# A change to a kernel

A Trainium2 kernel in raw Bass for eight cores. Each change is traced through the code before it is run; then its result is given, and at the end why.

## The inputs

From the reference program:

~~~python
kernel_name = 'mk_prb_d1_jaxref_4096_1995b4'
~~~

The reference program's inputs, by name, type and shape, before any split over the cores:

~~~text
L0_attn_x: float32 [1, 8192, 4096]
L0_attn_Wq: float32 [4096, 4096]
L0_attn_bq: float32 [4096]
L0_attn_Wk: float32 [4096, 4096]
L0_attn_bk: float32 [4096]
L0_attn_Wv: float32 [4096, 4096]
L0_attn_bv: float32 [4096]
L0_attn_bias_weight: float32 [16, 3]
L0_ffn_weight: float32 [4096, 4096]
~~~

## The kernel

This version passes the check below. Parts that the changes do not touch are left out, as marked.

~~~python
import contextlib
import math
import numpy as np
import ml_dtypes
import concourse.bass as bass
import concourse.mybir as mybir
F32 = mybir.dt.float32
BF16 = mybir.dt.bfloat16
A = mybir.AluOpType
AX = mybir.AxisListType.X
ACT = mybir.ActivationFunctionType
BF = ml_dtypes.bfloat16
L = 8192
DM = 4096
FS = 512
HD = 256
NM = 16
KCH = 32
NG = 8
NS = 16
MCN = 64
EPS = 1e-5
MAGIC = 12582912.0
KB = 1024
LA = 2
WSLOT = 12
TM = 3
def _build_tables():
# ... lines 29 to 32 left out
    C = np.zeros((n, n, n), dtype=np.float32)
# ... lines 34 to 49 left out
def host_constants():
    C, rev, met = _build_tables()
    biv = C[:, :, [4, 5, 6]]
    scale = 1.0 / math.sqrt(HD)
    bivf = np.ascontiguousarray(biv.transpose(2, 0, 1).reshape(3, 64)).astype(np.float32)
    rconst = np.tile(np.repeat(rev, 8)[None, :], (2, 1)).astype(np.float32)
    dconst = np.tile((scale * np.diag(rev * met)).reshape(1, 64), (2, 1)).astype(np.float32)
    return dict(bivf=bivf, rconst=rconst, dconst=dconst)
def build():
    nc = bass.Bass("TRN2", target_bir_lowering=False)
    d_x = nc.dram_tensor("x", [L, DM], F32, kind="ExternalInput").ap()
    d_xf = nc.dram_tensor("xf", [32, 4, 128, 2048], F32, kind="ExternalInput").ap()
    d_id = nc.dram_tensor("ident", [128, 128], BF16, kind="ExternalInput").ap()
    d_xsl = nc.dram_tensor("xsl", [L, FS], F32, kind="ExternalInput").ap()
    d_wq = nc.dram_tensor("wq", [NG, 128, 4, 512], F32, kind="ExternalInput").ap()
    d_wk = nc.dram_tensor("wk", [NG, 128, 4, FS], F32, kind="ExternalInput").ap()
    d_wv = nc.dram_tensor("wv", [NG, 128, 4, FS], F32, kind="ExternalInput").ap()
    d_wf = nc.dram_tensor("wf", [DM, DM], F32, kind="ExternalInput").ap()
    d_wfs = nc.dram_tensor("wfs", [NG, 128, 4, FS], F32, kind="ExternalInput").ap()
    d_bq = nc.dram_tensor("bq", [128, 4], F32, kind="ExternalInput").ap()
    d_bk = nc.dram_tensor("bk", [128, 4], F32, kind="ExternalInput").ap()
    d_bv = nc.dram_tensor("bv", [1, FS], F32, kind="ExternalInput").ap()
    d_bwT = nc.dram_tensor("bwT", [3, 2], F32, kind="ExternalInput").ap()
    d_bivf = nc.dram_tensor("bivf", [3, 64], F32, kind="ExternalInput").ap()
    d_rc = nc.dram_tensor("rconst", [2, 64], F32, kind="ExternalInput").ap()
    d_dc = nc.dram_tensor("dconst", [2, 64], F32, kind="ExternalInput").ap()
    d_out = nc.dram_tensor("out", [L, FS], F32, kind="ExternalOutput").ap()
    d_kscr = nc.dram_tensor("k_scr", [FS, L], BF16, kind="Internal").ap()
    d_qscr = nc.dram_tensor("q_scr", [FS, L], BF16, kind="Internal").ap()
    d_vscr = nc.dram_tensor("v_scr", [L, FS], BF16, kind="Internal").ap()
    d_rows = nc.dram_tensor("rows_scr", [3, L], F32, kind="Internal").ap()
    d_y0 = nc.dram_tensor("y0_scr", [L, HD], F32, kind="Internal").ap()
    ARENA_PP = 207 * KB + 512
    arena = nc.sbuf_tensor("arena", [128, ARENA_PP], mybir.dt.uint8).__enter__()
    base = nc.lookup_mloc(arena).addr
    def at(name, shape, dtype, off):
        end = off + int(np.prod(shape[1:])) * mybir.dt.size(dtype)
        assert end <= ARENA_PP, (name, end)
        return nc.alloc_sbuf_tensor_at(name, shape, dtype, offset=base + off)
    RA, RB, RC, RD, RE, RF = (0, 32 * KB, 64 * KB + 256, 96 * KB + 256, 128 * KB + 256, 160 * KB + 256)
    RG = RF + 32 * KB
# ... lines 91 to 94 left out
    V_res = at("Vres", [128, MCN, HD + 2], BF16, RB)
    wiT = at("wiT", [128, KCH, FS], BF16, RC)
    xn = [at(f"xn{i}", [128, KCH, 512], BF16, (RD, RE)[i]) for i in range(2)]
    wsum = [at(f"wsum{i}", [128, 16, 256], BF16, RD + 8 * KB * i) for i in range(3)]
    xa = [at(f"xa{i}", [128, 16, 128], BF16, RD + 24 * KB + 4 * KB * i) for i in range(10)]
    wqb = [at(f"wqb{i}", [128, 4, 512], BF16, RE + 4 * KB * i) for i in range(8)]
    wkl = [at(f"wkl{i}", [128, 2048], F32, (RE if i < 4 else RB - 32 * KB) + 8 * KB * i) for i in range(8)]
    ring = [at(f"ring{i}", [128, 2048], F32, RF + 8 * KB * i) for i in range(4)]
# ... lines 103 to 111 left out
    expS = [at(f"expS{i}", [128, 512], BF16, RF + 24 * KB + KB * i) for i in range(4)]
    q2 = [at(f"q2{i}", [128, 2, 512], BF16, RF + 28 * KB + 2 * KB * i) for i in range(2)]
    accs = at("accs", [128, 4, HD + 1], F32, RG + 4 * KB)
    xs = [at(f"xs{i}", [128, HD], F32, RE + 28 * KB + KB * i) for i in range(4)]
    yt = [at(f"yt{i}", [128, FS], F32, RF + 16 * KB + 2 * KB * i) for i in range(4)]
    _pk = [RG + 8 * KB + 256]
    def sb(n, s, d):
        off = _pk[0]
        t = at(n, s, d, off)
        _pk[0] = off + ((int(np.prod(s[1:])) * mybir.dt.size(d) + 31) // 32) * 32
        return t
# ... lines 123 to 129 left out
    tmpa = sb("tmpa", [128, 4], F32)
    tmpb = sb("tmpb", [128, 4], F32)
    tmpr = sb("tmpr", [128, 4], F32)
    nsx = sb("nsx", [128, 64], F32)
    assert _pk[0] <= RG + 12 * KB
    _pk[0] = RG + 12 * KB
    stat = sb("stat", [128, NM, 4, 4], F32)
    sx_all = sb("sx_all", [128, 64], F32)
# ... lines 138 to 161 left out
    pb = [es.enter_context(nc.psum_tensor(f"pb{i}", [128, 512], F32)) for i in range(8)]
# ... lines 163 to 165 left out
    def sem(name):
        return es.enter_context(nc.semaphore(name))
# ... lines 168 to 194 left out
    s_sr, s_ex, s_pv, s_ac, s_ae = sem("SCORE"), sem("EXP"), sem("PV"), sem("ACCDONE"), sem("ACCEV")
    s_l2 = [sem(f"L2LD{i}") for i in range(3)]
    s_t2 = sem("TILE2")
    s_xit = [sem(f"XITOK{h}") for h in range(2)]
    s_xs2 = sem("XISUMS")
    s_xs = [sem(f"XSLD{i}") for i in range(4)]
    s_xb, s_nrm = sem("XSBIAS"), sem("NORMALISED")
    s_yst = [sem(f"Y0ST{i}") for i in range(4)]
# ... lines 203 to 206 left out
    s_yb, s_y = sem("YBIAS"), sem("YFFN")
    s_ff = sem("FFNMM")
# ... lines 209 to 213 left out
    def units_of(m):
        if m < 4:
            return range(16 + 5 * (m - 2), 21 + 5 * (m - 2))
        return range(26 + 4 * (m - 4), min(30 + 4 * (m - 4), 4 * NM))
# ... lines 218 to 229 left out
    def ring_free(t):
        if t[0] == "tm":
            u = 4 * t[1] + t[2] // 2
            if t[1] >= TM:
                return (s_rg, ranged(u)) if early_range(t[1], t[2] // 2) else (s_bs, 2 * u + t[2] % 2 + 1)
            return (s_xnt[1], u + 1) if t[2] % 2 else (s_tg, 8 * u + 8)
        if t[0] == "fm":
            return s_xc, 8 * (t[1] - TM) + t[2] + 1
        if t[0] == "wq":
            return s_wqc, t[2] + 1
        return s_wvc, t[2] + 1
    def landed(t):
        if t[0] == "tm" and t[1] == 0 and t[2] >= 4:
            return s_tf[t[2] - 4], 16
        if t[0] in ("wq", "wv"):
            return (s_wql if t[0] == "wq" else s_wvl)[t[2]], 16
        n = pos[t]
        return s_ld[n % 4], 16 * (n // 4 + 1 - (3 if t[1] else 0))
    def tm_tile(m, g):
        if m == 0 and g >= 4:
            return first[g - 4], firstb[g - 4]
        n = pos["tm", m, g]
        return ring[n % 4], ringb[n % 4]
    def wq_tile(g):
        return first[g - 4] if g >= 4 else ring[pos["wq", 0, g] % 4]
    def early_range(m, lc):
        return m >= 7 and lc < 2
    def ranged(u):
        return sum(early_range(v // 4, v % 4) for v in range(u + 1))
    tiles2, nwf = [], 0
    for s in range(NS):
        per = [("tm", s, g) for g in range(8) if not early_range(s, g // 2)]
# ... lines 262 to 265 left out
        if s == WSLOT:
            per += [("wi", 0, g) for g in range(8)]
        if s > WSLOT:
            per += [("xi", 0, g) for g in range(4) if g // 2 == s - WSLOT - 1]
        tiles2.append(per)
    assert nwf == 64
    flat2 = [t for per in tiles2 for t in per]
    pos2 = {t: n for n, t in enumerate(flat2)}
    others = [t for t in flat2 if t[0] != "xi"]
    def ring2_free(t):
        if t[0] == "xi":
            return s_xit[1], 8 * t[1] + t[2] + 1
        return s_t2, others.index(t) + 1
    flat3 = [("xi", lt, g) for lt in range(NS) for g in range(8) if lt or g >= 4]
    pos3 = {t: n for n, t in enumerate(flat3)}
    products = dict(M1=("S1", "T1", ((0, 0, 1), (1, 1, 1))), M2=("S2", "B11", ((1, 0, 1), (1, 1, -1))),
                    M3=("A11", "T3", ((0, 1, 1), (1, 1, 1))), M4=("A22", "T4", ((0, 0, 1), (1, 0, 1))),
                    M5=("S5", "B22", ((0, 0, -1), (0, 1, 1))), M6=("S6", "T6", ((1, 1, 1),)),
                    M7=("S7", "T7", ((0, 0, 1),)))
    groups = ((("M5", "M1"), ("M2", "M7"), ("M3", "M4"), ("M6",)),
              (("M2", "M6"), ("M5", "M1"), ("M7", "M3"), ("M4",)))
    place = (dict(A11=0, A22=1, A12=2, S7=2, A21=3, S6=3, S5=4, S1=5, S2=6),
             dict(A11=7, A22=8, A12=9, S7=9, A21=4, S6=4, S5=5, S1=6, S2=2))
    ffn_at = {0: 0, 16: 1, 22: 2, 28: 3, 34: 4, 40: 5, 46: 6, 52: 7}
    def left(p, name):
        return xa[place[p][name]]
    def right(name):
        if name in ("T1", "T6", "T7"):
            return wsum[("T1", "T6", "T7").index(name)]
        a, b = dict(B11=(0, 0), T3=(0, 1), T4=(1, 0), B22=(1, 1))[name]
        return wiT[:, 16 * a:16 * a + 16, 256 * b:256 * b + 256]
    def norm_bank(m, j):
        return 7 if m == 1 else 6 + j % 2
    def tr_bank(m, t):
        return t_bank[m][t % len(t_bank[m])]
    def pv_done(i):
        s, mc = divmod(i, MCN)
        return (s_ac, 4 * (s + 1)) if mc == MCN - 1 else (s_pv, 63 * s + mc + 1)
    def xi_part(g):
        return g if g < 4 else (2, 3, 0, 1)[g - 4]
    def tile_src(t):
        kind, m, g = t
        if kind == "fm":
            return d_xf[2 * m + g % 2, g // 2]
        if kind == "xi":
            return d_xf[2 * m + g // 4, xi_part(g)]
        if kind == "tm":
            r = (4 * m + g // 2) * 128
            return d_x[r:r + 128, (g % 2) * 2048:(g % 2 + 1) * 2048]
        if kind == "wf":
            return d_wf[(g // 2) * 128:(g // 2 + 1) * 128, (g % 2) * 2048:(g % 2 + 1) * 2048]
        return {"wk": d_wk, "wv": d_wv, "wq": d_wq, "wi": d_wfs}[kind][g].rearrange("p a b -> p (a b)")
    def chunks(t, width):
        return t[:].rearrange("p (a b) -> p a b", b=width)
    def load(e, t):
        n = pos[t]
        if n >= 4:
            e.wait_ge(*ring_free(tiles[n - 4]))
        e.dma_start(out=ring[n % 4][:], in_=tile_src(t)).then_inc(landed(t)[0], 16)
    def sync_prog(e):
# ... lines 326 to 337 left out
        def k_chunk(h, c):
            e.dma_start(out=K_res[:, :, c * 1024:(c + 1) * 1024],
                        in_=d_kscr[h * HD:(h + 1) * HD, c * 1024:(c + 1) * 1024].rearrange(
                            "(a p) t -> p a t", p=128)).then_inc(s_kc[c], 16)
        def v_chunk(h, c):
            e.dma_start(out=V_res[:, 8 * c:8 * c + 8, 0:HD],
                        in_=d_vscr[c * 1024:(c + 1) * 1024, h * HD:(h + 1) * HD].rearrange(
                            "(a p) f -> p a f", p=128)).then_inc(s_vc[c], 16)
        def q_load(s):
            h, lt = divmod(s, NS)
            e.dma_start(out=q2[s % 2][:], in_=d_qscr[h * HD:(h + 1) * HD, lt * 512:(lt + 1) * 512].rearrange(
                "(a p) t -> p a t", p=128)).then_inc(s_q2[s % 2], 16)
# ... lines 350 to 366 left out
        for s in range(NS):
# ... lines 368 to 370 left out
            for k, t in enumerate(tiles2[s]):
                n = pos2[t]
                if n >= 3:
                    e.wait_ge(*ring2_free(flat2[n - 3]))
                e.dma_start(out=ring[n % 3][:], in_=tile_src(t)).then_inc(s_l2[n % 3], 16)
                if k == 1:
                    for lc in range(4):
                        r = s * 512 + lc * 128
                        if s >= 1:
                            e.wait_ge(s_yst[lc], 16 * s)
                        else:
                            e.wait_ge(s_pg, 12 * NM)
                        e.dma_start(out=xs[lc][:], in_=d_xsl[r:r + 128, 0:HD]).then_inc(s_xs[lc], 16)
        for c in range(8):
            i = 15 * MCN + 8 * c + 7
# ... lines 386 to 389 left out
        def y_load(lt, lc):
            r = lt * 512 + lc * 128
            if lt:
                e.wait_ge(s_out[lc], 16 * lt)
            e.wait_ge(s_yst[lc], 16 * (lt + 1))
            e.dma_start(out=yt[lc][:, 0:HD], in_=d_y0[r:r + 128, :]).then_inc(s_yl[lc], 16)
            e.dma_start(out=yt[lc][:, HD:FS], in_=d_xsl[r:r + 128, HD:FS]).then_inc(s_yl[lc], 16)
        def load3(t):
            n = pos3[t]
            if n >= 2:
                e.wait_ge(*ring2_free(flat3[n - 2]))
            e.dma_start(out=ring[n % 2][:], in_=tile_src(t)).then_inc(s_l3[n % 2], 16)
        e.wait_ge(s_t2, len(others))
        e.wait_ge(s_xit[1], 4)
        for s in range(NS, 2 * NS):
            lt = s - NS
            e.wait_ge(s_sr, MCN * s)
            if s + 1 < 2 * NS:
                q_load(s + 1)
            todo = [("xi", lt, g) for g in range(4, 8)] + [("xi", lt + 1, g) for g in range(4) if lt + 1 < NS]
            load3(todo[0])
            load3(todo[1])
            for lc in range(4):
                y_load(lt, lc)
            for t in todo[2:]:
                load3(t)
        for lc in range(4):
            e.wait_ge(s_out[lc], 16 * NS)
    def vector_prog(e):
        nv = [0]
        def then_self(inst):
            nv[0] += 1
            inst.then_inc(s_vself, 1)
        def wait_self():
            e.wait_ge(s_vself, nv[0])
# ... lines 425 to 427 left out
        def bilinear():
            e.wait_ge(s_cst, 16 * 7)
            e.wait_ge(s_amm, 1)
            then_self(e.tensor_mul(out=c_A[:], in0=pb[7][0:2, 0:64], in1=c_rc[:]))
            wait_self()
            then_self(e.tensor_add(out=c_A[:], in0=c_A[:], in1=c_dc[:]))
            then_self(e.tensor_copy(out=bqTb[:], in_=bqT[:]))
            wait_self()
            e.tensor_copy(out=c_Abf[:], in_=c_A[:]).then_inc(s_abf, 1)
        def range_half(src, g, last):
            then_self(e.reduce_max(out=mx2[:, g % 2, g // 2:g // 2 + 1], in_=src, axis=AX))
            e.tensor_reduce(out=mn2[:, g % 2, g // 2:g // 2 + 1], in_=src, axis=AX, op=A.min).then_inc(last, 1)
        def moments(m, lc):
# ... lines 441 to 443 left out
            for h in range(2):
                e.wait_ge(*landed(("tm", m, 2 * lc + h)))
                src = tm_tile(m, 2 * lc + h)[0]
                for i in range(4):
# ... lines 448 to 451 left out
                    else:
                        inst.then_inc(s_bs, 1)
            wait_self()
            e.wait_ge(s_bs, 2 * u + 2)
# ... lines 456 to 458 left out
        def means(m, lc):
            u = 4 * m + lc
            e.wait_ge(s_mv, u + 1)
            e.tensor_copy(out=stat[:, m, 1, lc:lc + 1], in_=st_mv[:, u % 8, 0:1]).then_inc(s_mean, 1)
        def rstds(m, lc):
            u = 4 * m + lc
            e.wait_ge(s_sd, u + 1)
            e.reciprocal(out=stat[:, m, 0, lc:lc + 1], in_=st_sd[:, u % 8:u % 8 + 1]).then_inc(s_rs, 1)
# ... lines 467 to 497 left out
        def norm_sum(m, j):
            e.wait_ge(s_sq, 8 * m + 2 * j + 2)
            if 4 * m + j >= 2:
                e.wait_ge(s_nm, 4 * m + j - 1)
            e.tensor_tensor(out=sqs[j % 2][:], in0=sq[0][:], in1=sq[1][:], op=A.add).then_inc(s_sqs, 1)
        def norm_max(m, j):
            e.wait_ge(s_nm, 4 * m + j + 1)
            e.reduce_max(out=nmx[:, j, m:m + 1], in_=pb[norm_bank(m, j)][:], axis=AX).then_inc(s_nr, 1)
        def centre(m, g):
            t = ring[pos["fm", m, g] % 4]
            p, part = g % 2, g // 2
            e.wait_ge(*landed(("fm", m, g)))
            if g == 0:
                e.wait_ge(s_bcm, 16 * (m - TM + 1))
                e.wait_ge(s_pg, 12 * (m - 1))
            e.tensor_tensor(out=xn[m % 2][:, 8 * part:8 * part + 8, 256 * p:256 * p + 256],
                            in0=chunks(t, 256), in1=bc[:, 1:2, 256 * p:256 * p + 256].broadcast_to([128, 8, 256]),
                            op=A.subtract).then_inc(s_xc, 1)
        def scale(m, r):
            n = 12 * m + r
            if r == 0:
                e.wait_ge(s_bcr, 16 * (m - TM + 1))
            e.wait_ge(s_pg, n + 1)
            e.tensor_tensor(out=pb[n % 6][:], in0=pb[n % 6][:], in1=bc[:, 0, :], op=A.mult).then_inc(s_sc, 1)
        def unit_stats(u):
            moments(u // 4, u % 4)
            means(u // 4, u % 4)
            spread(u // 4, u % 4)
        for lc in range(4):
# ... lines 527 to 529 left out
        def wq_cast(g):
            e.wait_ge(*landed(("wq", 0, g)))
            if g == 0:
                e.wait_ge(s_wkc, 8)
            e.tensor_copy(out=wqb[g][:], in_=chunks(wq_tile(g), 512)).then_inc(s_wqc, 1)
        def fold_evict(k):
            e.wait_ge(s_fold, k + 1)
            e.tensor_copy(out=wqT[:, k, :], in_=pb[f_bank[k % 4]][:]).then_inc(s_fev[1], 1)
# ... lines 538 to 552 left out
        for lc in range(4):
# ... lines 554 to 569 left out
        for lc in range(4):
# ... lines 571 to 595 left out
        then_self(e.reduce_max(out=nqk[:, 0:1], in_=nmx[:, 0:2, :].rearrange("p a b -> p (a b)"), axis=AX))
        e.reduce_max(out=nqk[:, 1:2], in_=nmx[:, 2:4, :].rearrange("p a b -> p (a b)"), axis=AX).then_inc(s_nq, 1)
        e.wait_ge(s_nsq, 1)
        then_self(e.tensor_mul(out=eb[:], in0=nsr[:, 0:1], in1=nsr[:, 1:2]))
# ... lines 600 to 602 left out
        def normalise(s):
            h, lt = divmod(s, NS)
            for lc in range(4):
                e.wait_ge(s_ae, 4 * s + lc + 1)
                then_self(e.reciprocal(out=rec[:, lc:lc + 1], in_=accs[:, lc, HD:HD + 1]))
            for lc in range(4):
                dst = xs[lc][:] if h == 0 else yt[lc][:, HD:FS]
                if lc == 0:
                    wait_self()
                e.wait_ge(*((s_xb, 4 * lt + lc + 1) if h == 0 else (s_y, 8 * (lt + 1))))
                e.scalar_tensor_tensor(out=dst, in0=accs[:, lc, 0:HD], scalar=rec[:, lc:lc + 1], in1=dst,
                                       op0=A.mult, op1=A.add).then_inc(s_nrm, 1)
        def stats2_end(s):
            wait_self()
            mean, rstd = stat[:, s, 1, :], stat[:, s, 0, :]
            hi, lo = stat[:, s, 2, :], stat[:, s, 3, :]
            cols = slice(4 * s, 4 * s + 4)
            late = slice(2, 4) if early_range(s, 0) else slice(0, 4)
            then_self(e.tensor_max(out=hi[:, late], in0=mx2[:, 0, late], in1=mx2[:, 1, late]))
            then_self(e.tensor_tensor(out=lo[:, late], in0=mn2[:, 0, late], in1=mn2[:, 1, late], op=A.min))
            wait_self()
            then_self(e.tensor_sub(out=tmpa[:], in0=hi, in1=mean))
            then_self(e.tensor_sub(out=tmpb[:], in0=mean, in1=lo))
            wait_self()
            then_self(e.tensor_max(out=tmpa[:], in0=tmpa[:], in1=tmpb[:]))
            wait_self()
            then_self(e.tensor_mul(out=tmpa[:], in0=tmpa[:], in1=rstd))
            wait_self()
            then_self(e.tensor_scalar(out=sx_all[:, cols], in0=tmpa[:], scalar1=1.0 / 127.0, scalar2=1e-8,
                                      op0=A.mult, op1=A.max))
            wait_self()
            then_self(e.reciprocal(out=tmpr[:], in_=sx_all[:, cols]))
            wait_self()
            e.tensor_mul(out=rmul[:, cols], in0=tmpr[:], in1=rstd).then_inc(s_rm, 1)
        def weight_mean():
            e.wait_ge(*ring2_free(("wf", 0, 63)))
            e.reduce_sum(out=wft[:], in_=wfp[:], axis=AX).then_inc(s_wfs, 1)
        def weight_scale():
            e.wait_ge(s_wfm, 1)
            then_self(e.tensor_scalar_mul(out=s_wcol[:], in0=pb[7][:, 0:1], scalar1=1.0 / (DM * DM)))
            wait_self()
            then_self(e.tensor_scalar_add(out=r_wcol[:], in0=s_wcol[:], scalar1=1e-8))
            wait_self()
            then_self(e.reciprocal(out=r_wcol[:], in_=r_wcol[:]))
            wait_self()
        def wi_group(t, g):
            then_self(e.tensor_scalar(out=t, in0=t, scalar1=r_wcol[:], scalar2=1.0,
                                      op0=A.mult, op1=A.min))
            wait_self()
            then_self(e.tensor_scalar(out=t, in0=t, scalar1=-1.0, scalar2=MAGIC, op0=A.max, op1=A.add))
            wait_self()
            e.tensor_scalar(out=wiT[:, 4 * g:4 * g + 4, :], in0=t, scalar1=MAGIC, scalar2=None,
                            op0=A.subtract).then_inc(s_t2, 1)
        def wi_sums():
            e.wait_ge(*ring2_free(("wi", 0, 7)))
            b11, b12, b21, b22 = right("B11"), right("T3"), right("T4"), right("B22")
            then_self(e.tensor_tensor(out=right("T1")[:], in0=b11, in1=b22, op=A.add))
            then_self(e.tensor_tensor(out=right("T6")[:], in0=b11, in1=b12, op=A.add))
            then_self(e.tensor_tensor(out=right("T7")[:], in0=b21, in1=b22, op=A.add))
            wait_self()
            then_self(e.tensor_tensor(out=b12, in0=b12, in1=b22, op=A.subtract))
            then_self(e.tensor_tensor(out=b21, in0=b21, in1=b11, op=A.subtract))
            wait_self()
        def xi_sums(lt, p):
            for q in range(2):
                e.wait_ge(s_xit[q], 8 * lt + 4 * p + 4)
            a11, a12, a21, a22 = (left(p, n) for n in ("A11", "A12", "A21", "A22"))
            done = 8 * lt + 1 if p else 8 * (lt - 1) + 5
            if p or lt:
                e.wait_ge(s_ff, done)
            then_self(e.tensor_tensor(out=left(p, "S5")[:], in0=a11[:], in1=a12[:], op=A.add))
            if p or lt:
                e.wait_ge(s_ff, done + 1)
            then_self(e.tensor_tensor(out=left(p, "S1")[:], in0=a11[:], in1=a22[:], op=A.add))
            then_self(e.tensor_tensor(out=left(p, "S2")[:], in0=a21[:], in1=a22[:], op=A.add))
            wait_self()
            then_self(e.tensor_tensor(out=a12[:], in0=a12[:], in1=a22[:], op=A.subtract))
            then_self(e.tensor_tensor(out=a21[:], in0=a21[:], in1=a11[:], op=A.subtract))
            wait_self()
            e.engine_nop().then_inc(s_xs2, 1)
        def xi_tile(t, lt, g):
            p, part = g // 4, xi_part(g)
            h = part // 2
            e.wait_ge(s_bc2, 16 * (lt + 1))
            x_ = chunks(t, 256)
            cols = slice(256 * p, 256 * p + 256)
            then_self(e.tensor_tensor(out=x_, in0=x_, in1=bc[:, 0:1, cols].broadcast_to([128, 8, 256]), op=A.subtract))
            wait_self()
            then_self(e.tensor_tensor(out=x_, in0=x_, in1=bc[:, 1:2, cols].broadcast_to([128, 8, 256]), op=A.mult))
            wait_self()
            if p == 0 and lt:
                e.wait_ge(s_ff, 8 * (lt - 1) + (5 if h else 4))
            elif p == 1:
                if lt or h == 0:
                    e.wait_ge(s_ff, 8 * lt if h else 8 * lt + 1)
                if lt == 0 and h:
                    for c in range(4):
                        e.wait_ge(s_yst[c], 16 * NS)
            for q in range(2):
                buf = left(p, "A" + "12"[q] + "12"[h])
                e.tensor_scalar(out=buf[:, 8 * (part % 2):8 * (part % 2) + 8, :], in0=x_[:, :, 128 * q:128 * q + 128],
                                scalar1=MAGIC, scalar2=MAGIC, op0=A.add, op1=A.subtract).then_inc(s_xit[q], 1)
        for s in range(NS):
            if s == WSLOT:
                weight_scale()
            for k, t in enumerate(tiles2[s]):
# ... lines 709 to 722 left out
                if t == ("tm", s, 7):
                    e.wait_ge(*ring2_free(t))
                    stats2_end(s)
                if t == ("wf", 0, 63):
                    weight_mean()
                if t == ("wi", 0, 7):
                    wi_sums()
            if s == NS - 1:
                xi_sums(0, 0)
        wait_self()
        then_self(e.tensor_scalar_mul(out=sx_all[:], in0=sx_all[:], scalar1=s_wcol[:]))
        wait_self()
        then_self(e.tensor_scalar_mul(out=nsx[:], in0=sx_all[:], scalar1=-1.0))
        wait_self()
        def xi_next(lt, g):
            n = pos3["xi", lt, g]
            e.wait_ge(s_l3[n % 2], 16 * (n // 2 + 1))
            xi_tile(ring[n % 2], lt, g)
        def ffn_out(lt, i):
            n = 8 * lt + i
            p = i // 4
            e.wait_ge(s_ff, n + 1)
            e.wait_ge(s_yb, 4 * lt + 2 * p + 2)
            if n:
                e.wait_ge(s_y, n)
            parts = [(c, t) for c, name in enumerate(groups[p][i % 4]) for t in products[name][2]]
            for c, (tok, half, sign) in parts:
                lc = 2 * p + tok
                dst = yt[lc][:, half * HD:(half + 1) * HD]
                col = 4 * lt + lc
                wait_self()
                inst = e.scalar_tensor_tensor(out=dst, in0=pb[7][:, c * HD:(c + 1) * HD],
                                              scalar=(sx_all if sign > 0 else nsx)[:, col:col + 1], in1=dst,
                                              op0=A.mult, op1=A.add)
                if (c, (tok, half, sign)) == parts[-1]:
                    inst.then_inc(s_y, 1)
                else:
                    then_self(inst)
        for lt in range(NS):
            normalise(NS + lt - 1)
            for p in range(2):
                nxt = (lt, 1) if p == 0 else (lt + 1, 0)
                more = nxt[0] < NS
                for i in range(4):
                    if more and i < 2:
                        xi_next(nxt[0], 4 * nxt[1] + 2 * i)
                        xi_next(nxt[0], 4 * nxt[1] + 2 * i + 1)
                    if more and i == 2:
                        xi_sums(*nxt)
                    ffn_out(lt, 4 * p + i)
        normalise(2 * NS - 1)
    def scalar_prog(e):
        def std(m, lc):
            u = 4 * m + lc
            e.wait_ge(s_mv, u + 1)
            if u >= 8:
                e.wait_ge(s_rs, u - 7)
            e.activation(out=st_sd[:, u % 8:u % 8 + 1], in_=st_mv[:, u % 8, 1:2], func=ACT.Sqrt, bias=c_eps[:]).then_inc(s_sd, 1)
        def evict(m, r):
# ... lines 782 to 808 left out
            else:
                dst = d_vscr[m * 512 + (r - 8) * 128:m * 512 + (r - 7) * 128, :]
            e.dma_start(out=dst, in_=ob[sl][:]).then_inc(s_ob[sl], 16)
        def wk_cast(g):
            e.wait_ge(s_wkl[g], 16)
            if g == 7:
                e.wait_ge(s_tdma, 16 * 32)
            e.copy(out=wkT[:, 4 * g:4 * g + 4, :], in_=chunks(wkl[g], 512)).then_inc(s_wkc, 1)
        def tr_evict(m, lc):
            for q in range(8):
                t = 8 * (4 * m + lc) + q
                e.wait_ge(s_tg, t + 1)
                e.copy(out=xn[m % 2][:, 4 * q:4 * q + 4, lc * 128:(lc + 1) * 128],
                       in_=pb[tr_bank(m, t)][:].rearrange("p (a b) -> p a b", b=128)).then_inc(s_te, 1)
        for lc in range(4):
            std(0, lc)
# ... lines 825 to 829 left out
        e.wait_ge(s_bqm, 1)
        e.copy(out=bqe[:], in_=pb[7][:, 0:4]).then_inc(s_bqe, 1)
        for k in range(0, 32, 2):
            e.wait_ge(s_fold, k + 1)
# ... lines 834 to 845 left out
        for lc in range(4):
# ... lines 847 to 852 left out
        for lc in range(4):
# ... lines 854 to 869 left out
        def acc_evict(s):
            for lc in range(4):
                e.wait_ge(s_ac, 4 * s + lc + 1)
                if s:
                    e.wait_ge(s_nrm, 4 * (s - 1) + lc + 1)
                else:
                    e.wait_ge(s_ob[lc], 16 * 48)
                e.copy(out=accs[:, lc, :], in_=pb[lc][:, 0:HD + 1]).then_inc(s_ae, 1)
# ... lines 878 to 886 left out
    def tensor_prog(e):
        e.wait_ge(s_cst, 16 * 7)
        e.matmul(pb[7][0:2, 0:64], c_bwT[:], c_bivf[:], start=True, stop=True).then_inc(s_amm, 1)
        def bias_mm():
            e.wait_ge(s_tdma, 16 * 32)
            e.wait_ge(s_abf, 1)
            for j in range(4):
                inst = e.matmul(pb[7][:, j:j + 1], c_T[:, (j // 2) * 128:(j // 2 + 1) * 128], bqTb[:, j:j + 1],
                                start=True, stop=True)
            inst.then_inc(s_bqm, 1)
        def bank_free(n):
            if n >= 6:
                e.wait_ge(s_ev, n - 5)
                k = n - 6
                m, r = divmod(k, 12)
                if r < 8:
                    e.wait_ge(s_sq, 8 * m + r + 1)
        def proj_group(m, r, w, k):
            n = 12 * m + r
            c = r % 4
            cols = slice(c * 128, (c + 1) * 128)
            x_ = xn[m % 2]
            if r < 8:
                lhs, rhs = w[:, k, cols], x_[:, k, :]
            else:
                lhs, rhs = x_[:, k, cols], w[:, k, :]
            return e.matmul(pb[n % 6][:], lhs, rhs, start=(k == 0), stop=(k == KCH - 1))
        def streamed(m, r0, w, ready):
            for r in range(r0, r0 + 4):
                bank_free(12 * m + r)
            for g in range(8):
                ready(g)
                for k in range(4 * g, 4 * g + 4):
                    for r in range(r0, r0 + 4):
                        inst = proj_group(m, r, w, k)
                        if k == KCH - 1:
                            inst.then_inc(s_pg, 1)
# ... lines 924 to 941 left out
        def transpose_unit(m, lc):
            for q in range(8):
                transpose_group(m, 8 * (4 * m + lc) + q)
        def by_group(m, r, w):
            bank_free(12 * m + r)
            for k in range(KCH):
                if m == 1 and r % 2 == 0 and k % 4 == 0:
                    transpose_group(2, 8 * (8 + r // 2 - 2) + k // 4)
                if m >= TM and r == 0 and k % 8 == 0:
                    e.wait_ge(s_xc, 8 * (m - TM) + 2 * (k // 8) + 2)
                inst = proj_group(m, r, w, k)
            inst.then_inc(s_pg, 1)
        def norm_mm(m, j):
            q = 4 * m + j
            e.wait_ge(s_sqs, q + 1)
            if q >= 2:
                e.wait_ge(s_nr, q - 1)
            if m == 1:
                e.wait_ge(s_nr, q)
            if q == 8:
                e.wait_ge(s_te, 96)
            e.matmul(pb[norm_bank(m, j)][:], ones_b[:], sqs[j % 2][:], start=True, stop=True).then_inc(s_nm, 1)
# ... lines 964 to 983 left out
        def tokens_ready(m):
            e.wait_ge(s_te, 32 * (m + 1))
# ... lines 986 to 1000 left out
        def k_ready0(g):
            e.wait_ge(s_wkc, g + 1)
        def q_ready0(g):
            if g + 2 < 8:
                fold(g + 2)
            for i in range(2):
                e.wait_ge(s_fev[i], 2 * (g + 1))
        def v_ready0(g):
            e.wait_ge(s_wvc, g + 1)
            if g >= 6:
                norm_mm(0, g - 4)
# ... lines 1012 to 1034 left out
        def qk(i):
            s, mc = divmod(i, MCN)
            if mc == 0:
                e.wait_ge(s_q2[s % 2], 16 * (s // 2 + 1))
            if s in (0, NS) and mc % 8 == 0:
                e.wait_ge(s_kc[mc // 8], 16 * (s // NS + 1))
            if i == 0:
                e.wait_ge(s_nr, 4 * NM)
            if i == 1:
                e.wait_ge(s_ev, 12 * NM)
            if i >= 3:
                e.wait_ge(s_ex, i - 2)
            for d in range(2):
                inst = e.matmul(pb[s_bank[i % 3]][:], K_res[:, d, mc * 128:(mc + 1) * 128], q2[s % 2][:, d, :],
                                start=(d == 0), stop=(d == 1))
            inst.then_inc(s_sr, 1)
        def pv(i):
            s, mc = divmod(i, MCN)
            e.wait_ge(s_ex, i + 1)
            if i == 0:
                e.wait_ge(s_one, 1)
            if s in (0, NS) and mc % 8 == 0:
                e.wait_ge(s_vc[mc // 8], 16 * (s // NS + 1))
            for lc in range(4):
                if mc == 0 and s:
                    e.wait_ge(s_ae, 4 * (s - 1) + lc + 1)
                inst = e.matmul(pb[lc][:, 0:HD + 1], expS[i % 4][:, lc * 128:(lc + 1) * 128], V_res[:, mc, 0:HD + 1],
                                start=(mc == 0), stop=(mc == MCN - 1))
                if mc == MCN - 1:
                    inst.then_inc(s_ac, 1)
            if mc < MCN - 1:
                inst.then_inc(s_pv, 1)
        def ffn(lt, i):
            n = 8 * lt + i
            p = i // 4
            if n == 0:
                e.wait_ge(*ring2_free(("wi", 0, 7)))
            if i % 4 == 0:
                e.wait_ge(s_xs2, 2 * lt + p + 1)
            if n:
                e.wait_ge(s_y, n)
            names = groups[p][i % 4]
            for c, name in enumerate(names):
                fa, fb = left(p, products[name][0]), right(products[name][1])
                for k in range(16):
                    inst = e.matmul(pb[7][:, c * HD:(c + 1) * HD], fa[:, k, :], fb[:, k, :],
                                    start=(c == 0 and k == 0), stop=(c == len(names) - 1 and k == 15))
            inst.then_inc(s_ff, 1)
        NI = 2 * NS * MCN
        for i in range(LA):
            qk(i)
        for i in range(NI):
            s, mc = divmod(i, MCN)
            if i == WSLOT * MCN:
                e.wait_ge(s_wfs, 1)
                e.matmul(pb[7][:, 0:1], ones_f[:], wft[:], start=True, stop=True).then_inc(s_wfm, 1)
            if s >= NS and mc in ffn_at:
                ffn(s - NS, ffn_at[mc])
            if i + LA < NI:
                qk(i + LA)
            pv(i)
    def gpsimd_prog(e):
        for dst, src in ((c_bwT, d_bwT), (c_bivf, d_bivf), (c_rc, d_rc), (c_dc, d_dc), (bkT, d_bk), (bqT, d_bq),
                         (c_id, d_id)):
            e.dma_start(out=dst[:], in_=src).then_inc(s_cst, 16)
        e.wait_ge(*landed(("tm", 0, 5)))
        for g in range(8):
# ... lines 1102 to 1109 left out
        rows = d_rows.rearrange("k (m c p) -> k m p c", c=4, p=128)
        def row_store(k, m, ready, done):
            e.wait_ge(ready, 4 * m + 4)
            e.dma_start(out=rows[k, m], in_=stat[:, m, k, :], allow_slow_non_contiguous=True).then_inc(done, 16)
        def row_load(k, m, done, landed_at, there):
            e.wait_ge(done, landed_at)
            e.dma_start(out=bc[:, k, :], in_=d_rows[k, m * 512:(m + 1) * 512].rearrange(
                "(a b) -> a b", a=1).partition_broadcast(128)).then_inc(there, 16)
# ... lines 1118 to 1133 left out
        e.wait_ge(s_pg, 12 * 15 + 8)
        e.memset(V_res[:, :, HD:HD + 2], 1.0).then_inc(s_one, 1)
        e.wait_ge(s_nr, 4 * NM)
        e.dma_start(out=bv_bc[:], in_=d_bv[0:1, :].partition_broadcast(128)).then_inc(s_bvl, 16)
        e.wait_ge(s_bvl, 16)
        def y0_store(s):
            for lc in range(4):
                r = s * 512 + lc * 128
                e.wait_ge(s_nrm, 4 * s + lc + 1)
                e.dma_start(out=d_y0[r:r + 128, :], in_=xs[lc][:]).then_inc(s_yst[lc], 16)
        def ffn_rows(lt):
            e.wait_ge(s_rowm, 16 * NM)
            e.wait_ge(s_rowf, 16 * (NS if lt else 1))
            if lt:
                e.wait_ge(s_xit[1], 8 * lt)
            e.dma_start(out=bc[:], in_=d_rows[1:3, lt * 512:(lt + 1) * 512].partition_broadcast(128)
                        ).then_inc(s_bc2, 16)
        for s in range(NS):
            if s:
                y0_store(s - 1)
            for lc in range(4):
                e.wait_ge(s_xs[lc], 16 * (s + 1))
                e.tensor_tensor(out=xs[lc][:], in0=xs[lc][:], in1=bv_bc[:, 0:HD], op=A.add).then_inc(s_xb, 1)
            e.wait_ge(s_rm, s + 1)
            e.dma_start(out=rows[2, s], in_=rmul[:, 4 * s:4 * s + 4],
# ... lines 1159 to 1161 left out
        def out_store(lt, lc):
            n = 4 * lt + lc
            r = lt * 512 + lc * 128
            e.wait_ge(s_nrm, 64 + n + 1)
            e.dma_start(out=d_out[r:r + 128, :], in_=yt[lc][:]).then_inc(s_out[lc], 16)
        def y_bias(lt, lc):
            e.wait_ge(s_yl[lc], 32 * (lt + 1))
            e.tensor_tensor(out=yt[lc][:, HD:FS], in0=yt[lc][:, HD:FS], in1=bv_bc[:, HD:FS],
                            op=A.add).then_inc(s_yb, 1)
        y0_store(NS - 1)
        for lt in range(NS):
            for lc in range(4):
                if lt:
                    out_store(lt - 1, lc)
            for lc in range(4):
                y_bias(lt, lc)
            if lt + 1 < NS:
                ffn_rows(lt + 1)
        for lc in range(4):
            out_store(NS - 1, lc)
    with nc.Block() as block:
# ... lines 1183 to 1199 left out
    def by_feature(w):
        return np.ascontiguousarray(w.T.reshape(NG, 4, 128, FS).transpose(0, 2, 1, 3))
# ... lines 1202 to 1224 left out
def assemble(results):
    return np.concatenate([np.asarray(r["out"]) for r in results],
                          axis=1).reshape(1, L, DM)
from concourse.bass_utils import run_bass_kernel_spmd
_NC_CACHE = {}
def kernel(**inputs):
    maps = make_in_maps(inputs, ncore=8)
    if "nc" not in _NC_CACHE:
        _NC_CACHE["nc"] = build()
    nc = _NC_CACHE["nc"]
    res = run_bass_kernel_spmd(nc, maps, core_ids=list(range(8)))
    return assemble(res.results)
~~~

## The check

Each version is built for the chip and then run in the instruction-level simulator with its race detector on. The run must end, and the outputs must be finite and agree with the reference within bounds. A version can fail by a data race, a semaphore race, a deadlock, NaN or inf, wrong values, a read of memory that it has not written, or a refusal by the build. The simulator fills memory that was never written with NaN and refuses most reads of bytes that still belong to an earlier tile. The race detector takes semaphore waits and drains, with what follows from them, as order. Queue order serves between TensorE's matmuls and transposes, except in the row-tile case below; on another engine it does not order a compute instruction's write after an earlier compute instruction's read, whatever the distance. It also counts as data races, when nothing orders them, two engines on one PSUM bank and 32-partition quadrant, reads included; two matmuls from different row tiles of one tiling mode into one bank and quadrant; and two Pool instructions in which different Q7 cores both read or both write the same 16 partitions, the cores being counted from each operand's start partition. A wait on an engine's compute instruction covers its earlier compute instructions. Most reads of SBUF or PSUM bytes last written under another tensor's name are refused, padding included.

## Change 1, to the kernel above

~~~diff
--- before.py
+++ after.py
@@ -95,8 +95,7 @@
     V_res = at("Vres", [128, MCN, HD + 2], BF16, RB)
     wiT = at("wiT", [128, KCH, FS], BF16, RC)
     xn = [at(f"xn{i}", [128, KCH, 512], BF16, (RD, RE)[i]) for i in range(2)]
-    wsum = [at(f"wsum{i}", [128, 16, 256], BF16, RD + 8 * KB * i) for i in range(3)]
-    xa = [at(f"xa{i}", [128, 16, 128], BF16, RD + 24 * KB + 4 * KB * i) for i in range(10)]
+    xi = [at(f"xi{i}", [128, KCH, 512], BF16, (RD, RE)[i]) for i in range(2)]
     wqb = [at(f"wqb{i}", [128, 4, 512], BF16, RE + 4 * KB * i) for i in range(8)]
     wkl = [at(f"wkl{i}", [128, 2048], F32, (RE if i < 4 else RB - 32 * KB) + 8 * KB * i) for i in range(8)]
     ring = [at(f"ring{i}", [128, 2048], F32, RF + 8 * KB * i) for i in range(4)]
@@ -112,7 +111,7 @@
     expS = [at(f"expS{i}", [128, 512], BF16, RF + 24 * KB + KB * i) for i in range(4)]
     q2 = [at(f"q2{i}", [128, 2, 512], BF16, RF + 28 * KB + 2 * KB * i) for i in range(2)]
     accs = at("accs", [128, 4, HD + 1], F32, RG + 4 * KB)
-    xs = [at(f"xs{i}", [128, HD], F32, RE + 28 * KB + KB * i) for i in range(4)]
+    xs = [at(f"xs{i}", [128, HD], F32, RE + KB * i) for i in range(4)]
     yt = [at(f"yt{i}", [128, FS], F32, RF + 16 * KB + 2 * KB * i) for i in range(4)]
     _pk = [RG + 8 * KB + 256]
     def sb(n, s, d):
@@ -130,7 +129,6 @@
     tmpa = sb("tmpa", [128, 4], F32)
     tmpb = sb("tmpb", [128, 4], F32)
     tmpr = sb("tmpr", [128, 4], F32)
-    nsx = sb("nsx", [128, 64], F32)
     assert _pk[0] <= RG + 12 * KB
     _pk[0] = RG + 12 * KB
     stat = sb("stat", [128, NM, 4, 4], F32)
@@ -195,8 +193,7 @@
     s_sr, s_ex, s_pv, s_ac, s_ae = sem("SCORE"), sem("EXP"), sem("PV"), sem("ACCDONE"), sem("ACCEV")
     s_l2 = [sem(f"L2LD{i}") for i in range(3)]
     s_t2 = sem("TILE2")
-    s_xit = [sem(f"XITOK{h}") for h in range(2)]
-    s_xs2 = sem("XISUMS")
+    s_xit = sem("XIPART")
     s_xs = [sem(f"XSLD{i}") for i in range(4)]
     s_xb, s_nrm = sem("XSBIAS"), sem("NORMALISED")
     s_yst = [sem(f"Y0ST{i}") for i in range(4)]
@@ -266,7 +263,7 @@
         if s == WSLOT:
             per += [("wi", 0, g) for g in range(8)]
         if s > WSLOT:
-            per += [("xi", 0, g) for g in range(4) if g // 2 == s - WSLOT - 1]
+            per += [("xi", 0, g) for g in range(8) if g // 4 == s - WSLOT - 1]
         tiles2.append(per)
     assert nwf == 64
     flat2 = [t for per in tiles2 for t in per]
@@ -274,26 +271,10 @@
     others = [t for t in flat2 if t[0] != "xi"]
     def ring2_free(t):
         if t[0] == "xi":
-            return s_xit[1], 8 * t[1] + t[2] + 1
+            return s_xit, 8 * t[1] + t[2] + 1
         return s_t2, others.index(t) + 1
-    flat3 = [("xi", lt, g) for lt in range(NS) for g in range(8) if lt or g >= 4]
+    flat3 = [("xi", lt, g) for lt in range(1, NS) for g in range(8)]
     pos3 = {t: n for n, t in enumerate(flat3)}
-    products = dict(M1=("S1", "T1", ((0, 0, 1), (1, 1, 1))), M2=("S2", "B11", ((1, 0, 1), (1, 1, -1))),
-                    M3=("A11", "T3", ((0, 1, 1), (1, 1, 1))), M4=("A22", "T4", ((0, 0, 1), (1, 0, 1))),
-                    M5=("S5", "B22", ((0, 0, -1), (0, 1, 1))), M6=("S6", "T6", ((1, 1, 1),)),
-                    M7=("S7", "T7", ((0, 0, 1),)))
-    groups = ((("M5", "M1"), ("M2", "M7"), ("M3", "M4"), ("M6",)),
-              (("M2", "M6"), ("M5", "M1"), ("M7", "M3"), ("M4",)))
-    place = (dict(A11=0, A22=1, A12=2, S7=2, A21=3, S6=3, S5=4, S1=5, S2=6),
-             dict(A11=7, A22=8, A12=9, S7=9, A21=4, S6=4, S5=5, S1=6, S2=2))
-    ffn_at = {0: 0, 16: 1, 22: 2, 28: 3, 34: 4, 40: 5, 46: 6, 52: 7}
-    def left(p, name):
-        return xa[place[p][name]]
-    def right(name):
-        if name in ("T1", "T6", "T7"):
-            return wsum[("T1", "T6", "T7").index(name)]
-        a, b = dict(B11=(0, 0), T3=(0, 1), T4=(1, 0), B22=(1, 1))[name]
-        return wiT[:, 16 * a:16 * a + 16, 256 * b:256 * b + 256]
     def norm_bank(m, j):
         return 7 if m == 1 else 6 + j % 2
     def tr_bank(m, t):
@@ -301,14 +282,12 @@
     def pv_done(i):
         s, mc = divmod(i, MCN)
         return (s_ac, 4 * (s + 1)) if mc == MCN - 1 else (s_pv, 63 * s + mc + 1)
-    def xi_part(g):
-        return g if g < 4 else (2, 3, 0, 1)[g - 4]
     def tile_src(t):
         kind, m, g = t
         if kind == "fm":
             return d_xf[2 * m + g % 2, g // 2]
         if kind == "xi":
-            return d_xf[2 * m + g // 4, xi_part(g)]
+            return d_xf[2 * m + g // 4, g % 4]
         if kind == "tm":
             r = (4 * m + g // 2) * 128
             return d_x[r:r + 128, (g % 2) * 2048:(g % 2 + 1) * 2048]
@@ -400,19 +379,17 @@
                 e.wait_ge(*ring2_free(flat3[n - 2]))
             e.dma_start(out=ring[n % 2][:], in_=tile_src(t)).then_inc(s_l3[n % 2], 16)
         e.wait_ge(s_t2, len(others))
-        e.wait_ge(s_xit[1], 4)
+        e.wait_ge(s_xit, 8)
         for s in range(NS, 2 * NS):
             lt = s - NS
             e.wait_ge(s_sr, MCN * s)
             if s + 1 < 2 * NS:
                 q_load(s + 1)
-            todo = [("xi", lt, g) for g in range(4, 8)] + [("xi", lt + 1, g) for g in range(4) if lt + 1 < NS]
-            load3(todo[0])
-            load3(todo[1])
             for lc in range(4):
+                if lt + 1 < NS:
+                    load3(("xi", lt + 1, 2 * lc))
+                    load3(("xi", lt + 1, 2 * lc + 1))
                 y_load(lt, lc)
-            for t in todo[2:]:
-                load3(t)
         for lc in range(4):
             e.wait_ge(s_out[lc], 16 * NS)
     def vector_prog(e):
@@ -609,7 +586,7 @@
                 dst = xs[lc][:] if h == 0 else yt[lc][:, HD:FS]
                 if lc == 0:
                     wait_self()
-                e.wait_ge(*((s_xb, 4 * lt + lc + 1) if h == 0 else (s_y, 8 * (lt + 1))))
+                e.wait_ge(s_xb if h == 0 else s_y, 4 * lt + lc + 1)
                 e.scalar_tensor_tensor(out=dst, in0=accs[:, lc, 0:HD], scalar=rec[:, lc:lc + 1], in1=dst,
                                        op0=A.mult, op1=A.add).then_inc(s_nrm, 1)
         def stats2_end(s):
@@ -653,36 +630,8 @@
             wait_self()
             e.tensor_scalar(out=wiT[:, 4 * g:4 * g + 4, :], in0=t, scalar1=MAGIC, scalar2=None,
                             op0=A.subtract).then_inc(s_t2, 1)
-        def wi_sums():
-            e.wait_ge(*ring2_free(("wi", 0, 7)))
-            b11, b12, b21, b22 = right("B11"), right("T3"), right("T4"), right("B22")
-            then_self(e.tensor_tensor(out=right("T1")[:], in0=b11, in1=b22, op=A.add))
-            then_self(e.tensor_tensor(out=right("T6")[:], in0=b11, in1=b12, op=A.add))
-            then_self(e.tensor_tensor(out=right("T7")[:], in0=b21, in1=b22, op=A.add))
-            wait_self()
-            then_self(e.tensor_tensor(out=b12, in0=b12, in1=b22, op=A.subtract))
-            then_self(e.tensor_tensor(out=b21, in0=b21, in1=b11, op=A.subtract))
-            wait_self()
-        def xi_sums(lt, p):
-            for q in range(2):
-                e.wait_ge(s_xit[q], 8 * lt + 4 * p + 4)
-            a11, a12, a21, a22 = (left(p, n) for n in ("A11", "A12", "A21", "A22"))
-            done = 8 * lt + 1 if p else 8 * (lt - 1) + 5
-            if p or lt:
-                e.wait_ge(s_ff, done)
-            then_self(e.tensor_tensor(out=left(p, "S5")[:], in0=a11[:], in1=a12[:], op=A.add))
-            if p or lt:
-                e.wait_ge(s_ff, done + 1)
-            then_self(e.tensor_tensor(out=left(p, "S1")[:], in0=a11[:], in1=a22[:], op=A.add))
-            then_self(e.tensor_tensor(out=left(p, "S2")[:], in0=a21[:], in1=a22[:], op=A.add))
-            wait_self()
-            then_self(e.tensor_tensor(out=a12[:], in0=a12[:], in1=a22[:], op=A.subtract))
-            then_self(e.tensor_tensor(out=a21[:], in0=a21[:], in1=a11[:], op=A.subtract))
-            wait_self()
-            e.engine_nop().then_inc(s_xs2, 1)
         def xi_tile(t, lt, g):
-            p, part = g // 4, xi_part(g)
-            h = part // 2
+            p, part = g // 4, g % 4
             e.wait_ge(s_bc2, 16 * (lt + 1))
             x_ = chunks(t, 256)
             cols = slice(256 * p, 256 * p + 256)
@@ -690,18 +639,13 @@
             wait_self()
             then_self(e.tensor_tensor(out=x_, in0=x_, in1=bc[:, 1:2, cols].broadcast_to([128, 8, 256]), op=A.mult))
             wait_self()
-            if p == 0 and lt:
-                e.wait_ge(s_ff, 8 * (lt - 1) + (5 if h else 4))
-            elif p == 1:
-                if lt or h == 0:
-                    e.wait_ge(s_ff, 8 * lt if h else 8 * lt + 1)
-                if lt == 0 and h:
-                    for c in range(4):
-                        e.wait_ge(s_yst[c], 16 * NS)
-            for q in range(2):
-                buf = left(p, "A" + "12"[q] + "12"[h])
-                e.tensor_scalar(out=buf[:, 8 * (part % 2):8 * (part % 2) + 8, :], in0=x_[:, :, 128 * q:128 * q + 128],
-                                scalar1=MAGIC, scalar2=MAGIC, op0=A.add, op1=A.subtract).then_inc(s_xit[q], 1)
+            if lt == 1 and g == 0:
+                for c in range(4):
+                    e.wait_ge(s_yst[c], 16 * NS)
+            if lt >= 2:
+                e.wait_ge(s_ff, 4 * (lt - 2) + 2 * p + 2)
+            e.tensor_scalar(out=xi[lt % 2][:, 8 * part:8 * part + 8, cols], in0=x_, scalar1=MAGIC, scalar2=MAGIC,
+                            op0=A.add, op1=A.subtract).then_inc(s_xit, 1)
         for s in range(NS):
             if s == WSLOT:
                 weight_scale()
@@ -725,51 +669,26 @@
                     stats2_end(s)
                 if t == ("wf", 0, 63):
                     weight_mean()
-                if t == ("wi", 0, 7):
-                    wi_sums()
-            if s == NS - 1:
-                xi_sums(0, 0)
         wait_self()
         then_self(e.tensor_scalar_mul(out=sx_all[:], in0=sx_all[:], scalar1=s_wcol[:]))
-        wait_self()
-        then_self(e.tensor_scalar_mul(out=nsx[:], in0=sx_all[:], scalar1=-1.0))
         wait_self()
         def xi_next(lt, g):
             n = pos3["xi", lt, g]
             e.wait_ge(s_l3[n % 2], 16 * (n // 2 + 1))
             xi_tile(ring[n % 2], lt, g)
-        def ffn_out(lt, i):
-            n = 8 * lt + i
-            p = i // 4
+        def ffn_out(lt, lc):
+            n = 4 * lt + lc
             e.wait_ge(s_ff, n + 1)
-            e.wait_ge(s_yb, 4 * lt + 2 * p + 2)
-            if n:
-                e.wait_ge(s_y, n)
-            parts = [(c, t) for c, name in enumerate(groups[p][i % 4]) for t in products[name][2]]
-            for c, (tok, half, sign) in parts:
-                lc = 2 * p + tok
-                dst = yt[lc][:, half * HD:(half + 1) * HD]
-                col = 4 * lt + lc
-                wait_self()
-                inst = e.scalar_tensor_tensor(out=dst, in0=pb[7][:, c * HD:(c + 1) * HD],
-                                              scalar=(sx_all if sign > 0 else nsx)[:, col:col + 1], in1=dst,
-                                              op0=A.mult, op1=A.add)
-                if (c, (tok, half, sign)) == parts[-1]:
-                    inst.then_inc(s_y, 1)
-                else:
-                    then_self(inst)
+            e.wait_ge(s_yb, n + 1)
+            e.scalar_tensor_tensor(out=yt[lc][:], in0=pb[7][:], scalar=sx_all[:, n:n + 1], in1=yt[lc][:],
+                                   op0=A.mult, op1=A.add).then_inc(s_y, 1)
         for lt in range(NS):
             normalise(NS + lt - 1)
-            for p in range(2):
-                nxt = (lt, 1) if p == 0 else (lt + 1, 0)
-                more = nxt[0] < NS
-                for i in range(4):
-                    if more and i < 2:
-                        xi_next(nxt[0], 4 * nxt[1] + 2 * i)
-                        xi_next(nxt[0], 4 * nxt[1] + 2 * i + 1)
-                    if more and i == 2:
-                        xi_sums(*nxt)
-                    ffn_out(lt, 4 * p + i)
+            for lc in range(4):
+                if lt + 1 < NS:
+                    xi_next(lt + 1, 2 * lc)
+                    xi_next(lt + 1, 2 * lc + 1)
+                ffn_out(lt, lc)
         normalise(2 * NS - 1)
     def scalar_prog(e):
         def std(m, lc):
@@ -1064,21 +983,16 @@
                     inst.then_inc(s_ac, 1)
             if mc < MCN - 1:
                 inst.then_inc(s_pv, 1)
-        def ffn(lt, i):
-            n = 8 * lt + i
-            p = i // 4
+        def ffn(lt, lc):
+            n = 4 * lt + lc
             if n == 0:
                 e.wait_ge(*ring2_free(("wi", 0, 7)))
-            if i % 4 == 0:
-                e.wait_ge(s_xs2, 2 * lt + p + 1)
+            e.wait_ge(s_xit, 8 * lt + 4 * (lc // 2) + 4)
             if n:
                 e.wait_ge(s_y, n)
-            names = groups[p][i % 4]
-            for c, name in enumerate(names):
-                fa, fb = left(p, products[name][0]), right(products[name][1])
-                for k in range(16):
-                    inst = e.matmul(pb[7][:, c * HD:(c + 1) * HD], fa[:, k, :], fb[:, k, :],
-                                    start=(c == 0 and k == 0), stop=(c == len(names) - 1 and k == 15))
+            for k in range(KCH):
+                inst = e.matmul(pb[7][:], xi[lt % 2][:, k, lc * 128:(lc + 1) * 128], wiT[:, k, :],
+                                start=(k == 0), stop=(k == KCH - 1))
             inst.then_inc(s_ff, 1)
         NI = 2 * NS * MCN
         for i in range(LA):
@@ -1088,8 +1002,8 @@
             if i == WSLOT * MCN:
                 e.wait_ge(s_wfs, 1)
                 e.matmul(pb[7][:, 0:1], ones_f[:], wft[:], start=True, stop=True).then_inc(s_wfm, 1)
-            if s >= NS and mc in ffn_at:
-                ffn(s - NS, ffn_at[mc])
+            if s >= NS and mc % 16 == 0:
+                ffn(s - NS, mc // 16)
             if i + LA < NI:
                 qk(i + LA)
             pv(i)
@@ -1145,7 +1059,7 @@
             e.wait_ge(s_rowm, 16 * NM)
             e.wait_ge(s_rowf, 16 * (NS if lt else 1))
             if lt:
-                e.wait_ge(s_xit[1], 8 * lt)
+                e.wait_ge(s_xit, 8 * lt)
             e.dma_start(out=bc[:], in_=d_rows[1:3, lt * 512:(lt + 1) * 512].partition_broadcast(128)
                         ).then_inc(s_bc2, 16)
         for s in range(NS):
~~~

### Trace

**Step 1. Hunks in the diff's order.**
- Buffers: `wsum` and `xa` go. `xi[0..1]`, bf16 [128, 32, 512] (32 KiB each), come at RD and RE.
- `xs` moves from RE+28K to RE+0..4K.
- `nsx` goes.
- Semaphores: the pair `s_xit` becomes one `s_xit`; `s_xs2` goes.
- `tiles2`: eight `xi` tiles for lt=0, four each in slots 13 and 14.
- `ring2_free`, `flat3` (now lt 1..15) and `pos3` follow; the product tables go; `xi_part` becomes `g % 4`.
- Sync phase 3: waits `s_xit` 8, then interleaves two `load3` with each `y_load`.
- Vector: `normalise` waits `s_y` at 4*lt+lc+1. `wi_sums` and `xi_sums` go, `xi_tile` writes `xi`, and `ffn_out` does one whole-bank update.
- Tensor: `ffn` does 32 matmuls into `pb[7]`, at mc 0, 16, 32, 48.
- Pool: `ffn_rows` waits the single `s_xit`.

**Step 2. Space and earlier owners of RD and RE.** `xi[0]` spans RD..RD+32K and `xi[1]` spans RE..RE+32K, the spans `xn[0]` and `xn[1]` hold. Both stay inside the arena below RF. `xs` at RE overlaps `xn[1]`, `wqb` and `wkl[0]`. Is the first `xs` load ordered after the projections? Sync has `e.wait_ge(s_pg, 12 * NM)` at s=0, so all 192 projection groups are complete. The DMA then fills all of `xs[lc]` under its own name. Later, `xi[1]` overwrites `xs`: at lt=1, g=0 `xi_tile` has `e.wait_ge(s_yst[c], 16 * NS)` for four c, so all y0 stores have landed. Closed by those waits. Some allocations are in lines not printed; no verdict rests on them.

**Step 3. Phase 2 `xi` tiles.** Slot 13 carries g=0..3 and slot 14 g=4..7. `xi_tile` increments `s_xit` once per tile in order, reaching 8. `ring2_free(("xi",0,g))` asks g+1, which agrees. The call itself is in unprinted vector lines. `xi[0]` parts: p=g//4 selects 256 columns and part=g%4 selects 8 chunks, so eight tiles cover 32 chunks × 512 columns. The source `d_xf[2*m+g//4, g%4]` has the same order. No unwritten column remains for `ffn(0, lc)`.

**Step 4. `ffn` and PSUM.** For lc=0 the wait is `s_xit` ≥ 4 (p=0 complete); for lc=2 it is 8. The lhs is [128,128] and rhs [128,512], so the output is 512 fp32, one bank. The Trainium skill's PSUM page puts one matmul output at most in one bank; this fits exactly. start only at k=0, stop at k=31. Reuse of `pb[7]` waits `s_y` n, against one increment per `ffn_out`. The n=0 call waits the last `wi` tile, which follows `weight_scale` on Vector, so the earlier read of `pb[7]` is covered. Closed.

**Step 5. Self-ordering on Vector.** Does `ffn_out` lack a wait that the removed code had? `sx_all` scaling is `then_self` followed by `wait_self()` before the loop, and each `ffn_out` now writes a distinct `yt[lc]` once. `normalise` reads the result after `s_y` ≥ 4*lt+lc+1, which counts that very instruction. Closed.

**Step 6. Reuse of `xi` buffers.** For lt=2, g=0: `s_ff` ≥ 4*0+0+2 = 2, so `ffn(0,0)` and `ffn(0,1)` are finished reading columns 0..255. For g=4: `s_ff` ≥ 4. For lt=15, g=4: 4*13+4 = 56, the last `ffn` of lt=13, same parity. Correct.

**Step 7. Sync phase 3, first trip (s=16, lt=0).** Sync's order is now:
`load3(xi,1,0)`, `load3(xi,1,1)`, `y_load(0,0)`, `load3(xi,1,2)`, `load3(xi,1,3)`, `y_load(0,1)`, and so on.
`load3(xi,1,0)` and `(xi,1,1)` are n=0 and 1 and go without a slot wait. `load3(xi,1,2)` is n=2 and waits `ring2_free(flat3[0])`, which is `s_xit` ≥ 8*1+0+1 = 9. Nothing after it on Sync is issued until Vector has finished `xi_tile` for (1,0).

**Step 8. Can Vector reach `s_xit` 9?** After `normalise(15)`, the loop at lt=0, lc=0 runs `xi_next(1, 0)` first. The load landed, so `s_l3[0]` ≥ 16 is met. `xi_tile` then has `e.wait_ge(s_bc2, 16 * (lt + 1))` with lt=1, so `s_bc2` ≥ 32. The 32 needs two row broadcasts: `ffn_rows(0)` and `ffn_rows(1)`.

**Step 9. When does Pool issue `ffn_rows(1)`?** Its last loop at lt=0 first runs `y_bias(0,0)`, `y_bias(0,1)`, `y_bias(0,2)`, `y_bias(0,3)`, and only then `if lt + 1 < NS: ffn_rows(lt + 1)`. `y_bias(0,1)` waits `s_yl[1]` ≥ 32, which takes both DMAs of `y_load(0,1)`. That `y_load` stands behind `load3(xi,1,2)` on Sync (step 7).

Could another call supply the second broadcast? The lines at the end of Pool's slot loop are partly unprinted, but the printed loop issues lt=1..15 itself, each after `s_xit` ≥ 8*lt, and `bc` must hold the rows of lt=0 until then. An earlier duplicate for lt=1 would break that count.

**Step 10. The cycle.**
- Sync at `load3(xi,1,2)` needs `s_xit` 9, stays at 8.
- Vector at `xi_next(1,0)` needs `s_bc2` 32, has 16.
- Pool at `y_bias(0,1)` needs `s_yl[1]` 32, has 0.

Does `y_load(0,0)` help? It serves only `y_bias(0,0)`. Are there other routes to `s_yl[1]`? Only `y_load` increments it in the printed code. The removed order issued only two tiles ahead of the four `y_load`s, and those tiles belonged to lt, whose rows were already in `bc`; the new order asks for lt+1's rows first. Tensor runs `ffn(0,0)`, then blocks at `ffn(0,1)` on `s_y` ≥ 1, since `ffn_out(0,0)` sits behind `xi_next(1,0)`. The whole core stops.

**Step 11. Remaining places.** `out_store` and the `s_out` counts keep their rhythm. `s_l3` increments alternate by n%2 and match the waits. `ring[2]`, under `yt`, is free after `s_t2` and `s_xit` 8. No race shows in phase 2.

**Step 12. Forecast.** Phases 1 and 2 and the first half-attention should run; at slot 16 three engines wait on one another, on every schedule, from plain wait counts. No earlier fault was found that would pre-empt it. The run is expected to end in deadlock.

Verdict before the run: it deadlocks (chance of passing: 4 in 100).

### Result

The version deadlocked.

~~~text
DeadlockException: Deadlock detected!
simulate(): machine quiescent with 5 timeline(s) still parked — deadlock:
  Core 0: DVE waits for PL, PL waits for SP, SP waits for DVE.
  Core 0: DVE is stuck at I-5072 (EventSemaphore, just before kernel.py:638): FFNBC (Sem160) is 16 and must be >= 32. PL I-41481 (DMACopy, kernel.py:1063) would add 16, but comes 9 instructions after I-41472, where PL is stuck; 14 more instructions would add to it.
  Core 0: PL is stuck at I-41472 (EventSemaphore, just before kernel.py:1083): YLD1 (Sem226) is 0 and must be >= 32. SP I-1218 (DMACopy, kernel.py:374) would add 16, but comes 5 instructions after I-1213, where SP is stuck; 31 more instructions would add to it.
  Core 0: SP is stuck at I-1213 (EventSemaphore, just before kernel.py:380): XIPART (Sem208) is 8 and must be >= 9. DVE I-5081 (TensorScalarPtr, kernel.py:647) would add 1, but comes 9 instructions after I-5072, where DVE is stuck; 119 more instructions would add to it.
  Core 0: PE is stuck at I-30704 (EventSemaphore, just before kernel.py:994): YFFN (Sem230) is 0 and must be >= 1. DVE I-5091 (TensorScalarPtr, kernel.py:683) would add 1, but comes 19 instructions after I-5072, where DVE is stuck; 63 more instructions would add to it.
  Core 0: ACT is stuck at I-11478 (EventSemaphore, just before kernel.py:802): SCORE (Sem199) is 1042 and must be >= 1043. PE I-30739 (Matmult, kernel.py:967) would add 1, but comes 35 instructions after I-30704, where PE is stuck; 1005 more instructions would add to it.
~~~

## Trying a fix

Steps 7 to 10 of the trace found this cycle. SP at XIPART 8 of 9 is `load3(("xi", 1, 2))`, PL at YLD1 0 of 32 is `y_bias(0, 1)`, and DVE at FFNBC 16 of 32 is `xi_next(1, 0)`. The four `y_load` calls must precede the slot-waiting loads.

~~~diff
--- before.py
+++ after.py
@@ -387,8 +387,8 @@
                 q_load(s + 1)
             for lc in range(4):
-                if lt + 1 < NS:
-                    load3(("xi", lt + 1, 2 * lc))
-                    load3(("xi", lt + 1, 2 * lc + 1))
                 y_load(lt, lc)
+            if lt + 1 < NS:
+                for g in range(8):
+                    load3(("xi", lt + 1, g))
         for lc in range(4):
             e.wait_ge(s_out[lc], 16 * NS)
~~~

`y_load` waits only for `s_out` and `s_yst`, which need `normalise(NS + lt - 1)` and earlier work, never tiles of lt+1. Pool then passes all four `y_bias` calls and issues `ffn_rows(lt + 1)`, so Vector frees the ring. The counts on `s_l3` and `s_yl` and the buffers stay the same. The remaining risk is a fault that the deadlock hid, such as a race on `xi` or wrong values; the printed waits for both were recounted and hold. Chance of passing: 90 in 100.

The patched version passed the check.

The run confirms that the cycle is gone and that no second fault was hidden; the patched version was not run on a chip. The patch cures the fault but gives up the interleaving, and also puts tiles 0 and 1 behind all four `y_load` calls. The words "must precede the slot-waiting loads" are too strong: from lt=1 on, tiles 0 and 1 wait for slots too and could stay ahead. By the code, issuing `ffn_rows(lt + 1)` before Pool's `y_bias` calls would also serve.

## Why change 1 failed

The deciding rule comes from the code: waits block an engine in program order, so a cycle forms when each missing increment lies behind another blocked wait. Before the change, the two tiles loaded ahead of the `y_load` calls belonged to lt, whose rows were already in `bc`. Pool's order of `y_bias` before `ffn_rows(lt + 1)` was therefore harmless. The same waits would hang a chip; not run.

The trace in hindsight. The forecast was right. Steps 7 to 10 decided it and hold.

Step 3 rested on unprinted Vector lines for the phase 2 calls; the reported `s_xit` of 8 confirms their count. Step 9 left the partly unprinted end of Pool's slot loop to inference; the reported `s_bc2` of 16 settles that only one broadcast had been added. The failing run stopped before the reuse counts in step 6 came into play; the patched version ran through them and passed.

To carry over. When a change moves a load ahead of others in a queue, list every input its consumer waits for and check that each producer engine issues that input before any wait that depends, through the reordered queue, on the consumer itself.
